# A change to a kernel

A Trainium2 kernel in raw Bass. Each change is traced through the code before it is run; then its result is given, and at the end why.

## The inputs

From the reference program:

~~~python
kernel_name = 'mk_flamingo_gated_d4_seqx_r4_c07a69'
~~~

The reference program's inputs, by name, type and shape:

~~~text
x: float32 [32, 112, 256]
ctx_1024: float32 [32, 375, 256]
mask_BxS2_bk0: bool [32, 375]
mask_BxSxS2_fk0: float32 [32, 112, 375]
mask_BxS2_bf1: bool [32, 375]
mask_BxSxS2_ik1: int32 [32, 112, 375]
g_xattn: float32 [4]
g_ffn: float32 [4]
L0_xattn_Wq: float32 [256, 256]
L0_xattn_bq: float32 [256]
L0_xattn_Wk: float32 [256, 256]
L0_xattn_bk: float32 [256]
L0_xattn_Wo: float32 [256, 256]
L0_xattn_bo: float32 [256]
L0_ffn_Wr: float32 [256, 8]
L0_ffn_norm_w: float32 [8, 256]
L0_ffn_Wg: float32 [8, 256, 512]
L0_ffn_Wu: float32 [8, 256, 512]
L0_ffn_Wd: float32 [8, 512, 256]
L0_ffn_f_norm: float32 [256]
L0_ffn_fWg: float32 [256, 128]
L0_ffn_fWu: float32 [256, 128]
L0_ffn_fWd: float32 [128, 256]
L1_ffn_ew: float32 [6, 3]
L1_ffn_act_w: float32 [6]
L1_ffn_We: float32 [20, 256, 256]
L1_ffn_be: float32 [20, 256]
L1_ffn_Wq: float32 [6, 256, 256]
L1_ffn_Wk: float32 [6, 256, 256]
L1_ffn_Wv: float32 [6, 256, 256]
L1_ffn_Wo: float32 [6, 256, 256]
L1_ffn_ln_g: float32 [256]
L1_ffn_ln_b: float32 [256]
L2_xattn_Wq: float32 [256, 256]
L2_xattn_bq: float32 [256]
L2_xattn_Wk: float32 [256, 256]
L2_xattn_bk: float32 [256]
L2_xattn_Wv: float32 [256, 256]
L2_xattn_bv: float32 [256]
L2_xattn_Wo: float32 [256, 256]
L2_xattn_bo: float32 [256]
L2_ffn_ternary_weight: int32 [256, 256]
L2_ffn_bias: float32 [256]
L2_ffn_act_scale: float32 []
L3_xattn_gamma: float32 [256]
L3_xattn_beta: float32 [256]
L3_ffn_router_w: float32 [8, 256]
L3_ffn_router_b: float32 [8]
L3_ffn_expert_weights: float32 [8, 256, 256]
~~~

## The kernel

This version passes the check below. Parts that the changes do not touch are left out, as marked.

~~~python
import concourse.bass as bass
from concourse import mybir
from itertools import count as counter
F32 = mybir.dt.float32
U32 = mybir.dt.uint32
I32 = mybir.dt.int32
U8 = mybir.dt.uint8
ALU = mybir.AluOpType
ACT = mybir.ActivationFunctionType
AX = mybir.AxisListType
B, S, D, L = 32, 112, 256, 375
P = 128
# ... lines 13 to 16 left out
ITERS = B // NB
# ... lines 18 to 23 left out
def sem(nc, name):
    return nc.alloc_semaphore(f"{name}_{next(SERIAL)}")
# ... lines 26 to 717 left out
E, F, F4, TOP_K, CAPACITY = 8, 512, 128, 2, 1024
FC = F // P
G = NB
GH = 2
HS = G // GH * S
ROWS = E * CAPACITY
TILES = 4
UR = TILES * P
RMS_EPS = 1e-6
DROPPED = 65536.0
def mixture_weights(k, w):
    nc = k.nc
    w.fwg = sb(nc, "fwg", [P, DC, F4], F32)
    w.fwu = sb(nc, "fwu", [P, DC, F4], F32)
    w.fwd = sb(nc, "fwd", [P, D], F32)
    w.f_norm = sb(nc, "f_norm", [P, DC], F32)
    w.wr = sb(nc, "wr", [P, DC, E], F32)
    w.norm = sb(nc, "norm", [P, E, DC], F32)
    w.iota_i = sb(nc, "iota_i", [S, E], I32)
    w.base_i = sb(nc, "base_i", [S, E], I32)
    w.iota = sb(nc, "iota", [S, E], F32)
    w.base = sb(nc, "base", [S, E], F32)
    w.counts = sb(nc, "counts", [S, E], F32)
    w.stats = sb(nc, "stats", [S, B, 6], F32)
    w.mean_var = sb(nc, "mean_var", [S, B, 2], F32)
    w.var_eps = sb(nc, "var_eps", [S, B], F32)
    w.rstd = sb(nc, "rstd", [S, B], F32)
    w.both_eps = sb(nc, "both_eps", [S, B], F32)
    w.r_inv = sb(nc, "r_inv", [S, B], F32)
    w.root = sb(nc, "root", [S, B], F32)
    w.xr_scale = sb(nc, "xr_scale", [S, B], F32)
    names = "shared_loaded norms_loaded iota_ready tables_done gate_scaled up_scaled stats_done mean_done scale_step xr_scales_done r_invs_done"
    w.s = {n: sem(nc, n) for n in names.split()}
def token_scales(k, w, pool, g, part):
    s = w.s
    cut = slice(g * G, (g + 1) * G)
    half, neg_half = k.half[0:S, 0:G], k.neg_half[0:S, 0:G]
    if part == 0:
        pool.wait_ge(s["mean_done"], (g + 1) * G)
        pool.tensor_scalar(w.both_eps[:, cut], w.mean_var[:, cut, 1], 1.0 + RMS_EPS, LN_EPS * RMS_EPS, ALU.mult, ALU.add).then_inc(s["scale_step"], 1)
        pool.wait_ge(s["scale_step"], 4 * g + 1)
        pool.tensor_tensor(w.xr_scale[:, cut], w.both_eps[:, cut], neg_half, ALU.pow).then_inc(s["xr_scales_done"], 1)
    elif part == 1:
        pool.tensor_tensor(w.root[:, cut], w.both_eps[:, cut], half, ALU.pow).then_inc(s["scale_step"], 1)
        pool.tensor_scalar(w.var_eps[:, cut], w.mean_var[:, cut, 1], LN_EPS, None, ALU.add).then_inc(s["scale_step"], 1)
    else:
        pool.wait_ge(s["scale_step"], 4 * g + 3)
        pool.tensor_tensor(w.rstd[:, cut], w.var_eps[:, cut], neg_half, ALU.pow).then_inc(s["scale_step"], 1)
        pool.wait_ge(s["scale_step"], 4 * g + 4)
        pool.tensor_tensor(w.r_inv[:, cut], w.root[:, cut], w.rstd[:, cut], ALU.mult).then_inc(s["r_invs_done"], 1)
def route_tokens(k, w):
    nc = k.nc
    GROUPS = B // G
    HJ = G // GH
    with nc.cleanup_on_exit():
        xr = sb(nc, "xr", [S, 2, G, D], F32)
        xr_t = sb(nc, "xr_t", [P, 2, DC, G * S], F32)
        logits = sb(nc, "logits", [S, G, E], F32)
        top = sb(nc, "top", [S, G], F32)
        exps = sb(nc, "exps", [S, G, E], F32)
        total = sb(nc, "total", [S, G], F32)
        probs = sb(nc, "probs", [S, G, E], F32)
        best = sb(nc, "best", [S, G, 8], F32)
        best_at = sb(nc, "best_at", [S, G, 8], U32)
        best_f = sb(nc, "best_f", [S, G, 8], F32)
        route = sb(nc, "route", [S, TOP_K, G, E], F32)
        routes = sb(nc, "routes", [S, G, E], F32)
        group_count = sb(nc, "group_count", [S, E], F32)
        place = sb(nc, "place", [S, G, E], F32)
        late = sb(nc, "late", [S, G, E], F32)
        picked = sb(nc, "picked", [S, 2, TOP_K, G, E], F32)
        row_late = sb(nc, "row_late", [S, 2, TOP_K, G], F32)
        put_f = sb(nc, "put_f", [S, TOP_K, G], F32)
        put_at = sb(nc, "put_at", [S, 2, TOP_K, G], U32)
        over = sb(nc, "over", [S, G], F32)
        kept = sb(nc, "kept", [S, G], F32)
        shared_coef = sb(nc, "shared_coef", [S, G], F32)
        coef_sum = sb(nc, "coef_sum", [S, G], F32)
        self_gain = sb(nc, "self_gain", [S, G], F32)
        gated = sb(nc, "gated", [P, GH, HS], F32)
        hidden = sb(nc, "hidden", [P, GH, HS], F32)
        XT, GATE, UP, LOGITS, PLACES, DOWN = 0, 2, 3, 4, 5, 6
# ... lines 800 to 806 stand in the diff
                for e in range(E):
                    sp.dma_start(w.wg[:, e, :, :], k.inputs["L0_ffn_Wg"][e].rearrange("(c p) f -> p c f", p=P)).then_inc(w.expert_loaded[e], 16)
                    sp.dma_start(w.wu[:, e, :, :], k.inputs["L0_ffn_Wu"][e].rearrange("(c p) f -> p c f", p=P)).then_inc(w.expert_loaded[e], 16)
                    sp.dma_start(w.wd[:, e, :, :], k.inputs["L0_ffn_Wd"][e].rearrange("(c p) d -> p c d", p=P)).then_inc(w.expert_loaded[e], 16)
            @block.gpsimd
            def _(pool):
                for part in range(3):
                    token_scales(k, w, pool, GROUPS - 1, part)
                pool.wait_ge(k.queue_zeroed, k.zero_dmas * 16)
                for g in range(GROUPS):
# ... lines 817 to 826 stand in the diff
                def link(ins):
                    step[0] += 1
                    ins.then_inc(s["dve_step"], 1)
                    dve.wait_ge(s["dve_step"], step[0])
                def each(col, width):
                    return col.unsqueeze(2).broadcast_to([S, G, width])
# ... lines 833 to 839 stand in the diff
                        x = g * G + j
                        dve.tensor_scalar(xr[:, g % 2, j, :], k.x_sb[:, x, :], w.mean_var[:, x, 0:1], w.xr_scale[:, x:x + 1],
                                          ALU.subtract, ALU.mult).then_inc(s["normed"], 1)
                def shift_logits(g):
                    cut = slice(g * G, (g + 1) * G)
                    dve.wait_ge(s["logits_done"], g + 1)
                    dve.wait_ge(w.s["r_invs_done"], g + 1)
                    link(dve.tensor_tensor(logits[:, :, :], k.ps[0:S, LOGITS, 0:G * E].rearrange("p (g e) -> p g e", g=G),
                                           each(w.r_inv[:, cut], E), ALU.mult))
                    link(dve.tensor_reduce(top[:, :], logits[:, :, :], AX.X, ALU.max))
                    dve.tensor_tensor(logits[:, :, :], logits[:, :, :], each(top[:, :], E), ALU.subtract).then_inc(s["logits_read"], 1)
                def pick(g):
                    dve.wait_ge(s["exps_done"], g + 1)
                    link(dve.tensor_reduce(total[:, :], exps[:, :, :], AX.X, ALU.add))
                    link(dve.reciprocal(total[:, :], total[:, :]))
                    link(dve.tensor_tensor(probs[:, :, :], exps[:, :, :], each(total[:, :], E), ALU.mult))
                    for j in range(G):
                        ins = dve.max(best[:, j, :], probs[:, j, :])
                    link(ins)
                    for j in range(G):
                        ins = dve.max_index(best_at[:, j, :], best[:, j, :], probs[:, j, :])
                    link(ins)
                    link(dve.tensor_copy(best_f[:, :, :], best_at[:, :, :]))
                    for r in range(TOP_K):
                        ins = dve.tensor_tensor(route[:, r, :, :], w.iota[:, :].unsqueeze(1).broadcast_to([S, G, E]), each(best_f[:, :, r], E), ALU.is_equal)
                    link(ins)
                    dve.tensor_tensor(routes[:, :, :], route[:, 0, :, :], route[:, 1, :, :], ALU.add).then_inc(s["routes_done"], 1)
                    dve.wait_ge(s["routes_done"], g + 1)
                    dve.tensor_reduce(group_count[:, :], routes[:, :, :].rearrange("p g e -> p e g"), AX.X, ALU.add)
                def hide(g, h):
                    n = GH * g + h
                    dve.wait_ge(s["gated_done"], n + 1)
                    dve.wait_ge(s["up_done"], n + 1)
                    dve.tensor_tensor(hidden[:, h, :], gated[:, h, :], k.ps[:, UP, 0:HS], ALU.mult).then_inc(s["hidden_done"], 1)
                def find_rows(g):
                    dve.wait_ge(s["places_done"], g + 1)
                    place_ps = k.ps[0:S, PLACES, 0:G * E].rearrange("p (g e) -> p g e", g=G)
                    dve.tensor_scalar(late[:, :, :], place_ps, float(CAPACITY), None, ALU.is_ge)
                    ins = dve.scalar_tensor_tensor(place[:, :, :], place_ps, float(CAPACITY - 1), w.base[:, :].unsqueeze(1).broadcast_to([S, G, E]),
                                                   ALU.min, ALU.add)
                    link(ins)
                    dve.tensor_tensor(w.counts[:, :], w.counts[:, :], group_count[:, :], ALU.add).then_inc(s["places_read"], 1)
                    for i, t in enumerate((place, late)):
                        for r in range(TOP_K):
                            ins = dve.tensor_tensor(picked[:, i, r, :, :], route[:, r, :, :], t[:, :, :], ALU.mult)
                    link(ins)
# ... lines 886 to 892 stand in the diff
                    tg = k.tg[0:S, 4:5]
                    for r in range(TOP_K):
                        dve.tensor_copy(w.fetch_at[:, r, cut], row_late[:, 0, r, :])
                    link(dve.tensor_tensor(over[:, :], row_late[:, 1, 0, :], row_late[:, 1, 1, :], ALU.max))
                    dve.tensor_scalar(shared_coef[:, :], over[:, :], tg, None, ALU.mult)
                    link(dve.tensor_scalar(kept[:, :], over[:, :], -1.0, 1.0, ALU.mult, ALU.add))
                    link(dve.tensor_scalar(kept[:, :], kept[:, :], tg, None, ALU.mult))
                    for r in range(TOP_K):
                        ins = dve.tensor_tensor(w.coef[:, r, cut], best[:, :, r], kept[:, :], ALU.mult)
                    link(ins)
                    link(dve.tensor_tensor(coef_sum[:, :], w.coef[:, 0, cut], w.coef[:, 1, cut], ALU.add))
                    link(dve.tensor_scalar(coef_sum[:, :], coef_sum[:, :], tg, None, ALU.add))
                    link(dve.tensor_tensor(self_gain[:, :], coef_sum[:, :], w.r_inv[:, cut], ALU.mult))
                def add_self(g):
                    for j in range(G):
                        x = k.x_sb[:, g * G + j, :]
                        dve.scalar_tensor_tensor(x, xr[:, g % 2, j, :], self_gain[:, j:j + 1], x, ALU.mult, ALU.add).then_inc(s["self_added"], 1)
                def add_shared(g):
                    for j in range(G):
                        x = k.x_sb[:, g * G + j, :]
                        pair, u = divmod(g * G + j, 2)
                        if u == 0:
                            dve.wait_ge(s["down_done"], pair + 1)
                        dve.wait_ge(s["self_added"], g * G + j + 1)
                        dve.scalar_tensor_tensor(x, k.ps[0:S, DOWN + pair % 2, u * D:(u + 1) * D], shared_coef[:, j:j + 1], x,
                                                 ALU.mult, ALU.add).then_inc(s["added"], 1)
                normalise(0)
                for g in range(GROUPS):
                    shift_logits(g)
                    hide(g, 0)
                    pick(g)
                    hide(g, 1)
                    find_rows(g)
                    if g + 1 < GROUPS:
                        normalise(g + 1)
                    set_gains(g)
                    add_self(g)
                    add_shared(g)
            @block.scalar
            def _(act):
                def copy(n):
                    g, q = divmod(n, 4)
                    h, c = divmod(q, DC)
                    act.wait_ge(s["transposed"], n + 1)
                    if g >= 2:
                        act.wait_ge(s["up_done"], GH * (g - 1))
                    act.activation(xr_t[:, g % 2, c, h * HS:(h + 1) * HS], k.ps[:, XT + n % 2, 0:HS], ACT.Copy).then_inc(s["xt_copied"], 1)
                def gelu(n):
                    act.wait_ge(s["gate_done"], n + 1)
                    if n >= 2:
                        act.wait_ge(s["hidden_done"], n - 1)
                    act.activation(gated[:, n % GH, :], k.ps[:, GATE, 0:HS], ACT.Gelu).then_inc(s["gated_done"], 1)
                for n in range(4):
                    copy(n)
                for g in range(GROUPS):
                    act.wait_ge(s["logits_read"], g + 1)
                    act.activation(exps[:, :, :], logits[:, :, :], ACT.Exp).then_inc(s["exps_done"], 1)
                    for h in range(GH):
                        gelu(GH * g + h)
                    if g + 1 < GROUPS:
                        for q in range(4):
                            copy(4 * (g + 1) + q)
            @block.tensor
            def _(pe):
                def transpose(g):
                    for q in range(4):
                        h, c = divmod(q, DC)
                        n = 4 * g + q
                        if n >= 2:
                            pe.wait_ge(s["xt_copied"], n - 1)
                        for i in range(HJ):
                            if c == 0:
                                pe.wait_ge(s["normed"], G * g + h * HJ + i + 1)
                            mm = pe.transpose(k.ps[:, XT + n % 2, i * S:(i + 1) * S], xr[:, g % 2, h * HJ + i, c * P:(c + 1) * P], k.ident[0:S, 0:S])
                        mm.then_inc(s["transposed"], 1)
                def route_rows(g):
                    pe.wait_ge(s["xt_copied"], 4 * (g + 1))
                    if g:
                        pe.wait_ge(s["logits_read"], g)
                    for j in range(G):
# ... lines 973 to 1008 left out
                for g in range(GROUPS):
# ... lines 1010 to 1012 left out
                    if g + 1 < GROUPS:
                        transpose(g + 1)
                    down(g)
                    if g + 1 < GROUPS:
# ... lines 1017 to 1125 left out
def add_outputs(k, w):
    nc = k.nc
    with nc.cleanup_on_exit():
        fetch = sb(nc, "fetch", [S, TOP_K, G], U32)
        coef = sb(nc, "coef", [S, TOP_K, G], F32)
        fetched = sb(nc, "fetched", [S, TOP_K, G, D], F32)
        with nc.Fori(0, B // G) as it, nc.cleanup_on_exit():
# ... lines 1133 to 1135 left out
            with nc.Block() as block:
                @block.vector
                def _(dve):
# ... lines 1139 to 1141 left out
                    for j in range(G):
                        x = batch(k.x_sb, first + j)
                        dve.wait_ge(in_sb[j], 16 * TOP_K)
                        for r in range(TOP_K):
                            if r:
                                dve.wait_ge(s["added"], TOP_K * j + r)
                            dve.scalar_tensor_tensor(x, fetched[:, r, j, :], coef[:, r, j:j + 1], x, ALU.mult, ALU.add).then_inc(s["added"], 1)
                @block.gpsimd
                def _(pool):
                    pool.wait_ge(s["fetch_ready"], 1)
                    for j in range(G):
                        for r in range(TOP_K):
                            pool.indirect_dma_start(fetched[:, r, j, :], None, k.outputs[:, :],
                                                    bass.IndirectOffsetOnAxis(ap=fetch[:, r, j:j + 1], axis=0)).then_inc(in_sb[j], 16)
def mixture_of_experts(k, w):
    nc = k.nc
    with nc.cleanup_on_exit():
# ... lines 1159 to 1161 left out
        w.fetch_at = sb(nc, "fetch_at", [S, TOP_K, B], U32)
        w.coef = sb(nc, "coef", [S, TOP_K, B], F32)
# ... lines 1164 to 1171 left out
STREAMS = NB // PAIR
# ... lines 1173 to 1202 left out
        be = sb(nc, "be", [EDGES, D], F32)
# ... lines 1204 to 1303 left out
def searched_network(k):
    nc = k.nc
    edges = searched_edges()
    with nc.cleanup_on_exit():
# ... lines 1308 to 1340 left out
        GROUPS = ITERS * STREAMS
# ... lines 1342 to 1354 left out
        stats_at = {last_item(g - STREAMS) - 3: g for g in range(STREAMS, GROUPS)}
        input_at = {last_item(g - STREAMS) - 1: g for g in range(STREAMS, GROUPS)}
        final_at = {last_item(g) + 5: g for g in range(GROUPS)}
# ... lines 1358 to 2355 left out
def build(nc, k):
    k.nc = nc
    with nc.cleanup_on_exit(), nc.allow_non_contiguous_dma(reason="bias vectors as columns"):
# ... lines 2359 to 2367 left out
        k.queue = nc.dram_tensor("queue", (ROWS, D), F32).ap()
        k.outputs = nc.dram_tensor("outputs", (ROWS, D), F32).ap()
        k.zeros = sb(nc, "zeros", [P, 2 * D], F32)
        k.zero_dmas = ROWS // (2 * P)
# ... lines 2372 to 2419 left out
~~~

## The check

Each version is built for the chip and then run in the instruction-level simulator with its race detector on. The run must end, and the outputs must be finite and agree with the reference within bounds. A version can fail by a data race, a semaphore race, a deadlock, NaN or inf, wrong values, a read of memory that it has not written, or a refusal by the build. The simulator fills memory that was never written with NaN and refuses most reads of bytes that still belong to an earlier tile.

## Change 1, to the kernel above

~~~diff
--- before.py
+++ after.py
@@ -800,7 +800,7 @@
         names = ("normed transposed xt_copied logits_done logits_read exps_done best_found routes_done places_done places_read dve_step put_ready "
                  "gate_done gated_done up_done hidden_done down_done self_added added")
         s = {n: sem(nc, n) for n in names.split()}
-        scattered = [sem(nc, f"scattered{g}") for g in range(GROUPS)]
+        scattered = [[sem(nc, f"scattered{g}_{r}") for r in range(TOP_K)] for g in range(GROUPS)]
         with nc.Block() as block:
             @block.sync
             def _(sp):
@@ -817,10 +817,13 @@
                     pool.wait_ge(s["put_ready"], g + 1)
                     for j in range(G):
                         for r in range(TOP_K):
+                            if j:
+                                pool.wait_ge(scattered[g][r], 16 * j)
                             pool.indirect_dma_start(k.queue[:, :], bass.IndirectOffsetOnAxis(ap=put_at[:, g % 2, r, j:j + 1], axis=0), xr[:, g % 2, j, :], None,
-                                                    bounds_check=ROWS - 1, oob_is_err=False).then_inc(scattered[g], 16)
+                                                    bounds_check=ROWS - 1, oob_is_err=False).then_inc(scattered[g][r], 16)
                 for g in range(GROUPS):
-                    pool.wait_ge(scattered[g], 16 * G * TOP_K)
+                    for r in range(TOP_K):
+                        pool.wait_ge(scattered[g][r], 16 * G)
             @block.vector
             def _(dve):
                 step = [0]
@@ -833,7 +836,8 @@
                 def normalise(g):
                     dve.wait_ge(w.s["xr_scales_done"], g + 1)
                     if g >= 2:
-                        dve.wait_ge(scattered[g - 2], 16 * G * TOP_K)
+                        for r in range(TOP_K):
+                            dve.wait_ge(scattered[g - 2][r], 16 * G)
                         dve.wait_ge(s["transposed"], 4 * (g - 1))
                         dve.wait_ge(s["self_added"], G * (g - 1))
                     for j in range(G):
@@ -886,7 +890,8 @@
                     link(dve.tensor_reduce(row_late[:, :, :, :], picked[:, :, :, :, :], AX.X, ALU.add))
                     link(dve.scalar_tensor_tensor(put_f[:, :, :], row_late[:, 1, :, :], DROPPED, row_late[:, 0, :, :], ALU.mult, ALU.add))
                     if g >= 2:
-                        dve.wait_ge(scattered[g - 2], 16 * G * TOP_K)
+                        for r in range(TOP_K):
+                            dve.wait_ge(scattered[g - 2][r], 16 * G)
                     dve.tensor_copy(put_at[:, g % 2, :, :], put_f[:, :, :]).then_inc(s["put_ready"], 1)
                 def set_gains(g):
                     cut = slice(g * G, (g + 1) * G)
~~~

### Trace

1. The hunks, in order.
- Hunk 1: `scattered` changes from a list of GROUPS semaphores to GROUPS lists of TOP_K = 2 semaphores, named `scattered{g}_{r}`.
- Hunk 2, Pool: before each scatter with j > 0 a wait `scattered[g][r] >= 16 * j` is added. The increment goes to `scattered[g][r]`. The final wait becomes two waits of `16 * G` per group.
- Hunk 3, Vector, `normalise`: the wait on `scattered[g - 2]` becomes two waits of `16 * G`. It guards `xr[:, g % 2]`.
- Hunk 4, Vector, `find_rows`: the same replacement, guarding `put_at[:, g % 2]`.
No buffer, shape, bank or operand of a compute instruction changes.

2. Sizes. NB is on a line left out. `HS = G // GH * S` must fit 512 fp32 columns in one bank, since `k.ps[:, XT + n % 2, 0:HS]` uses bank indices, so G // 2 * 112 <= 512, that is G <= 8 for an even G. G = 8 gives GROUPS = 4 and HS = 448. The argument below uses G = 8; it holds for G = 4 with GROUPS = 8 as well.

3. Counts. Before: one group issued G * TOP_K = 16 scatters of 16 each, total 256, and `16 * G * TOP_K` = 256. After: for each r, 8 scatters of 16, total 128, and `16 * G` = 128. All three consumers use 128 for both r. The totals match.

4. Can the new Pool wait block for ever? Group 0, in program order:
- j=0: r=0 issues with no wait, `scattered[0][0]` goes to 16; r=1 issues, `scattered[0][1]` goes to 16.
- j=1: r=0 waits for 16 on `scattered[0][0]`, which the already issued j=0 scatter supplies; r=1 likewise on the other semaphore.
- j=4: waits for 64; four scatters j=0..3 of that r were issued before.
- j=7: waits for 112 = 7 * 16; seven were issued.
Each wait needs only increments from DMAs ahead of it on the same queue. Those DMAs wait on nothing of their own, since DMA engines do not wait on semaphores. Each issued DMA therefore completes and the wait passes.

5. Does a dropped row withhold its increment? Late tokens have `put_f` of 65536 or more, skipped under `bounds_check=ROWS - 1, oob_is_err=False`. A DMA whose rows were partly skipped still has to bring its 16. The old wait for 256 needed every one of the 16 DMAs to deliver its full increment, so any missing one would have stopped the old final wait. The new intermediate waits need no more from each DMA than that.

6. Can a wait be met by the wrong increments? The Trainium skill's DMA page warns that two DMAs in flight on one semaphore can make an intermediate value pass before the earlier one has landed. At the wait for 16 * j, exactly j DMAs have been issued on `scattered[g][r]`, so 16 * j is the whole amount issued, and reaching it needs every share of every one. At j=1 the other DMA in flight, r=1, increments `scattered[0][1]` and cannot fill the count. This is what the split by r provides: with one semaphore, r=0's wait at j=1 could not name its own DMA. Vector's waits for 128 are likewise the whole total of the semaphore. No semaphore race follows.

7. Cross-group reuse. Are there increments to `scattered[g]` from another group? Each g has its own pair, and no semaphore is cleared in the printed loop. After j=7 of group 0 the last two scatters are still in flight while Pool goes to `put_ready >= 2`; group 1 uses `put_at[:, 1]`, `xr[:, 1]` and its own pair. No shared bytes are written.

8. Write-after-read on `xr`. `normalise(2)` writes `xr[:, 0]`, which group 0's 16 scatters read. It now waits `scattered[0][0] >= 128` and `scattered[0][1] >= 128`, covering all 16. `normalise(3)` does the same for group 1. `normalise(0)` and `normalise(1)` write fresh halves. The PE read stays guarded by `transposed` and the DVE read by `self_added`, both retained.

9. Write-after-read on `put_at`. `find_rows(2)` writes `put_at[:, 0]`, after both waits on group 0. The indices are read by the scatters themselves, either during generation or by completion, so full completion covers both.

10. A cycle between Vector and Pool? `normalise(g + 1)` at g=1 waits for group 0's scatters. These need `put_ready >= 1`, incremented in `find_rows(0)`, earlier on Vector. `find_rows(2)` also waits only for group 0. At g=2, `normalise(3)` waits for group 1, whose `put_ready >= 2` came from `find_rows(1)`. Pool in group g waits only for put_ready g + 1 and its own DMAs. Pool's slower pace delays Vector but there is no back edge. Before the loop, `token_scales` for the last group and `queue_zeroed` are waited exactly as before.

11. Writes to `k.queue`. Do two scatters hit the same row? The two routes of a token are different experts, so r=0 and r=1 land in different expert ranges; different tokens have different places, and clamped places are sent out of bounds. The change only adds order between scatters of one r; the pair r=0/r=1 stays as free as before, and no ordering edge is removed.

12. Exit. For the last two groups no Vector wait exists; Pool's closing loop waits for 128 on both r of every group before the block ends, so later readers of the queue and the cleanup of the semaphores follow completion. Any use of `scattered` in the unseen PE lines is not printed; PE has no printed operation that touches `put_at` or the queue.

13. Legality. The added Pool waits are plain `wait_ge` on a semaphore object; every use printed indexes both levels: `[g][r]`, `[g - 2][r]`. The comprehension's r is local, and GROUPS is defined above it. The number of semaphores grows by GROUPS, 4 (or 8 for G = 4). The core has 256. Printed allocations in this scope are 11 + 19 + 8 or 16, plus `expert_loaded` and others; the total cannot be formed, as other allocations lie in lines left out.

14. Weighing. No fault was found. The riskiest new access is the intermediate wait `16 * j` with a DMA of the other r in flight, closed by `.then_inc(scattered[g][r], 16)` on a semaphore per r. The replaced guards cover both r with the right total. What remains is the semaphore budget, where growth is small. The forecast is that the version will pass, more slowly in the scatter phase.

Verdict before the run: it passes the check (chance of passing: 94 in 100).

### Result

The version passed the check. It also gave the right result on a Trainium2 chip.

## Why change 1 passed

A near version failed with a semaphore race:

~~~text
SemaphoreRace: Pool (I-3142) waits for semaphore $158 scattered0_194 >= 16, which can be met by Pool (I-3136) (incremented it to 16) and also by Pool (I-3139) (incremented it to 32): on hardware the wait may pass after either.
~~~

From that version to this one:

~~~diff
--- before.py
+++ after.py
@@ -801,5 +801,5 @@
                  "gate_done gated_done up_done hidden_done down_done self_added added")
         s = {n: sem(nc, n) for n in names.split()}
-        scattered = [sem(nc, f"scattered{g}") for g in range(GROUPS)]
+        scattered = [[sem(nc, f"scattered{g}_{r}") for r in range(TOP_K)] for g in range(GROUPS)]
         with nc.Block() as block:
             @block.sync
@@ -818,10 +818,11 @@
                     for j in range(G):
                         for r in range(TOP_K):
-                            if TOP_K * j + r >= 2:
-                                pool.wait_ge(scattered[g], 16 * (TOP_K * j + r - 1))
+                            if j:
+                                pool.wait_ge(scattered[g][r], 16 * j)
                             pool.indirect_dma_start(k.queue[:, :], bass.IndirectOffsetOnAxis(ap=put_at[:, g % 2, r, j:j + 1], axis=0), xr[:, g % 2, j, :], None,
-                                                    bounds_check=ROWS - 1, oob_is_err=False).then_inc(scattered[g], 16)
+                                                    bounds_check=ROWS - 1, oob_is_err=False).then_inc(scattered[g][r], 16)
                 for g in range(GROUPS):
-                    pool.wait_ge(scattered[g], 16 * G * TOP_K)
+                    for r in range(TOP_K):
+                        pool.wait_ge(scattered[g][r], 16 * G)
             @block.vector
             def _(dve):
@@ -836,5 +837,6 @@
                     dve.wait_ge(w.s["xr_scales_done"], g + 1)
                     if g >= 2:
-                        dve.wait_ge(scattered[g - 2], 16 * G * TOP_K)
+                        for r in range(TOP_K):
+                            dve.wait_ge(scattered[g - 2][r], 16 * G)
                         dve.wait_ge(s["transposed"], 4 * (g - 1))
                         dve.wait_ge(s["self_added"], G * (g - 1))
@@ -889,5 +891,6 @@
                     link(dve.scalar_tensor_tensor(put_f[:, :, :], row_late[:, 1, :, :], DROPPED, row_late[:, 0, :, :], ALU.mult, ALU.add))
                     if g >= 2:
-                        dve.wait_ge(scattered[g - 2], 16 * G * TOP_K)
+                        for r in range(TOP_K):
+                            dve.wait_ge(scattered[g - 2][r], 16 * G)
                     dve.tensor_copy(put_at[:, g % 2, :, :], put_f[:, :, :]).then_inc(s["put_ready"], 1)
                 def set_gains(g):
~~~

The riskiest place is the new wait in the middle of a group's stream of scatters. Each scatter adds 16 to its semaphore, and the Trainium skill's DMA page says that up to 16 engines finish independently. With two DMAs in flight on one semaphore and no order between their increments, a count below the full total does not show which one landed.

In the near version both routes share `scattered[g]`. `if TOP_K * j + r >= 2:` first holds at j=1, r=0, where the wait is for 16 * (2 + 0 - 1) = 16. Two scatters, worth 32, have been issued by then. The message names that wait: `scattered0_194 >= 16`, which Pool I-3136 (to 16) or I-3139 (to 32) can meet.

This version gives each route its own semaphore through `.then_inc(scattered[g][r], 16)`, and waits with `pool.wait_ge(scattered[g][r], 16 * j)`. At that point exactly j scatters have been issued on it, so 16 * j is everything issued and only their full completion reaches it. The other route's scatter may still be in flight, but it counts elsewhere. The waits of `16 * G` are again the full total of each semaphore.

The rule comes from the message and the DMA page together.

The trace in hindsight. The forecast was right. Step 6 decided it: exactly j DMAs are issued on a semaphore when 16 * j is awaited. Steps 3, 4 and 8 to 10 recount correctly.

Step 11 is false in "The change only adds order between scatters of one r". Pool waits in program order, so the r=1 wait at j=1 also holds back the r=0 scatter of j=2 until the r=1 scatter of j=0 has landed. Its finding stands, since order is only added.

G = 8 or 4 in step 2 rests on the left-out value of `NB`; the argument does not need it. The pass settles step 13's open semaphore total. It does not show whether any row was dropped in the run, so step 5 rests on its own argument: the old wait for 256 already needed every increment.

To carry over. When a wait is added inside a stream of DMAs to keep a limited number in flight, check at each wait that its value equals everything issued so far on that semaphore, or that each increment it does not count is ordered after those it counts. If another DMA is in flight on it and its increment is ordered neither after the wait nor after the earlier one's, the earlier one's completion cannot be named.
